# A change to a kernel

A Trainium2 kernel in Tile for eight cores. Each change is traced through the code before it is run; then its result is given, and at the end why.

## The inputs

From the reference program:

~~~python
kernel_name = 'mk_adj_preln_d4_adj_r2_d4028e'
~~~

The reference program's inputs, by name, type and shape, before any split over the cores:

~~~text
x: bfloat16 [3327, 256]
adj: bfloat16 [3327, 3327]
L0_gnn_W: bfloat16 [256, 256]
L0_gnn_a: bfloat16 [512, 1]
L0_gnn_wtrans: bfloat16 [512, 256]
L1_gnn_W: bfloat16 [256, 256]
L1_gnn_b: bfloat16 [256]
L2_gnn_weight: bfloat16 [256, 256]
L3_gnn_t: bfloat16 [1]
L3_gnn_weight: bfloat16 [256, 256]
~~~

## The kernel

This version passes the check below. Parts that the changes do not touch are left out, as marked.

~~~python
from contextlib import ExitStack
from concourse import bass, mybir
from concourse.masks import make_identity
ALU = mybir.AluOpType
ACT = mybir.ActivationFunctionType
AX = mybir.AxisListType
BF = mybir.dt.bfloat16
F32 = mybir.dt.float32
I32 = mybir.dt.int32
N = 3327
D = 256
OWN = 416
NT = 4
SZ = [112, 112, 96, 96]
OFF = [0, 112, 224, 320]
# ... lines 16 to 22 stand in the diff
GROUPS = [list(range(8))]
def input_shard_spec():
    return {}
def kernel(tc, ins, outs):
    nc = tc.nc
    x, adj, out = ins["x"], ins["adj"], outs[0]
    with (
        tc.sbuf_pool(name="sb", bufs=1) as sb,
        tc.sbuf_pool(name="wk", bufs=2) as wk,
        tc.psum_pool(name="ps", bufs=1) as ps,
    ):
        def acc_tile(t, shape, dt, nm):
            return ps.tile(shape, dt, name=nm, tag=f"acc{t}")
        def z_tile(shape, dt, nm):
            return ps.tile(shape, dt, name=nm, tag="z", bufs=2)
        def m_tile(shape, dt, nm):
            return ps.tile(shape, dt, name=nm, tag="m", bufs=2)
        def load_rows(eng, pid, dst, src, f, t):
            body = bass.AP(src, 0, [[NK * f, 128], [f, NK - 1], [1, f]])
            kn = KN[t] - (t == 3)
            rows = body[bass.ds(pid * 16, 16), K0[t]:K0[t] + kn, :].rearrange("p a f -> a p f")
            eng.dma_start(out=dst[0:16 * kn, t, 0:f], in_=rows)
            if t == 3:
                tail = bass.AP(src, (NK - 1) * f, [[NK * f, 127], [1, f]])
                last = (pid * OWN + (OWN - 1)) % N
                eng.dma_start(out=dst[80:95, t, 0:f], in_=tail[bass.ds(pid * 16, 15), :])
                eng.dma_start(out=dst[95:96, t, 0:f], in_=src[bass.ds(last, 1), :])
        front = ExitStack()
        front.enter_context(tc.manual_schedule())
        W0 = sb.tile([128, 2, D], BF, name="W0")
        abc = sb.tile([128, 2, D], BF, name="abc")
        xin = sb.tile([128, NT, D], BF, name="xin")
        A = sb.tile([128, NT, 3328], BF, name="A")
        warm = sb.tile([128, 512], BF, name="warm")
        idf = sb.tile([128, 128], F32, name="idf")
        idb = sb.tile([128, 128], BF, name="idb")
        epst = sb.tile([128, 1], F32, name="epst")
        m1t = sb.tile([128, 1], F32, name="m1t")
        onesA = sb.tile([128, 32], BF, name="onesA")
        U2B = sb.tile([128, NK, 32], BF, name="U2B")
        sel = sb.tile([128, 2], F32, name="sel")
        mv = sb.tile([128, NT, 2], F32, name="mv")
# ... lines 65 to 85 stand in the diff
        def keep_warm(n):
# ... lines 87 to 101 stand in the diff
        nc.gpsimd.affine_select(out=MP[:, NK - 1, 0:1], in_=MP[:, NK - 1, 0:1], compare_op=ALU.is_ge, fill=0.0, base=126, pattern=[[0, 1]], channel_multiplier=-1)
        class Exchange:
            def __init__(self, dst, w):
                self.dst, self.w = dst, w
                self.es = ExitStack()
                self.cc = self.es.enter_context(tc.collective(replica_groups=GROUPS, shared_outs=[dst[:]], sems=NT))
                self.inc = [0] * NT
            def view(self, t):
                return self.dst[:, K0[t]:K0[t] + KN[t], 0:self.w]
            def send(self, t, src):
                self.inc[t] = self.cc.remote_dma_broadcast_einops(
                    self.view(t), src[:SZ[t], 0:self.w], remote_sem=self.cc.sems[t],
                    repeat="R (a p) f -> S (R p) a f", sizes={"p": 16})
            def finish(self):
                for t in range(NT):
                    self.cc.wait_inc(self.cc.sems[t], self.inc[t], acquire=[self.view(t)])
# ... lines 118 to 141 stand in the diff
            nc.vector.bn_stats(out=st[:SZ[t]], in_=xin[:SZ[t], t, :])
            nc.vector.bn_aggr(out=mv[:SZ[t], t, :], in_=st[:SZ[t]])
# ... lines 144 to 278 stand in the diff
            Pn = sb.tile([128, 3328], BF, name="Pn")
            rm = sb.tile([128, 1], F32, name="rm")
# ... lines 281 to 291 stand in the diff
                    nc.vector.tensor_scalar(out=Xf[:s], in0=Xf[:s], scalar1=sgn, scalar2=None, op0=ALU.mult)
                    nc.vector.tensor_scalar(out=E[:s], in0=At, scalar1=0.0, scalar2=1.0, op0=ALU.is_gt, op1=ALU.subtract)
                    nc.vector.scalar_tensor_tensor(out=Xf[:s], in0=E[:s], scalar=1e30, in1=Xf[:s], op0=ALU.mult, op1=ALU.add)
                    nc.vector.tensor_reduce(out=rm[:s], in_=Xf[:s], axis=AX.X, op=ALU.max)
                    nc.vector.tensor_scalar(out=Xf[:s], in0=Xf[:s], scalar1=rm[:s], scalar2=None, op0=ALU.subtract)
                    nc.scalar.activation(out=Pn[:s], in_=Xf[:s], func=ACT.Exp)
                    nc.vector.scalar_tensor_tensor(out=Pn[:s], in0=At, scalar=0.0, in1=Pn[:s], op0=ALU.is_gt, op1=ALU.mult)
                    Pv = Pn[:s].rearrange("i (P k) -> i k P", k=NK)
                    for tj in range(NT):
# ... lines 301 to 315 stand in the diff
        W2r = sb.tile([128, 2, D], BF, name="W2r")
        nc.sync.dma_start(out=W2r[:], in_=ins["L2_gnn_weight"][:, :].rearrange("(b p) f -> p b f", p=128))
        W3 = sb.tile([128, 2, D], BF, name="W3")
        nc.sync.dma_start(out=W3[:], in_=ins["L3_gnn_weight"][:, :].rearrange("(b p) f -> p b f", p=128))
        b1 = sb.tile([128, D], BF, name="b1")
        nc.sync.dma_start(out=b1[:], in_=ins["L1_gnn_b"][:].unsqueeze(0).partition_broadcast(128))
        tsb = sb.tile([128, 1], BF, name="tsb")
        nc.sync.dma_start(out=tsb[:], in_=ins["L3_gnn_t"][:].unsqueeze(0).partition_broadcast(128))
        body0 = ExitStack()
        body0.enter_context(tc.manual_schedule())
        def spread(nm, pd):
            ds = wk.tile([128, OWN], F32, name="ds")
            nc.vector.tensor_copy(ds[:, 0:224], pd[:, 0:224])
            nc.scalar.copy(ds[:, 224:OWN], pd[:, 224:OWN])
            return ds
        def to_columns(nm, ds):
            pr = m_tile([128, NT, 2], F32, "pr" + nm)
            for t in range(NT):
                nc.tensor.matmul(pr[:SZ[t], t, :], lhsT=ds[:, OFF[t]:OFF[t] + SZ[t]], rhs=sel[:], start=True, stop=True)
            return pr
        def collect(nm, pr, res):
            nc.vector.tensor_copy(res[:112, 0:2, :], pr[:112, 0:2, :])
            nc.vector.tensor_copy(res[:96, 2:4, :], pr[:96, 2:4, :])
        rs = sb.tile([128, NT, 2], F32, name="rs")
        dsum = sb.tile([128, NT, 2], F32, name="dsum")
        lnd = sb.tile([128, NT], F32, name="lnd")
        neg = sb.tile([128, NT], F32, name="neg")
        dis = sb.tile([128, NT], F32, name="dis")
        rec = sb.tile([128, NT, 2], F32, name="rec")
        emp = sb.tile([128, NT], F32, name="emp")
        sg2 = sb.tile([128, 2, D], BF, name="sg2")
        Wd = sb.tile([128, 2, D], BF, name="Wd")
        ts = sb.tile([128, 1], F32, name="ts")
        omt = sb.tile([128, 1], F32, name="omt")
        cb = sb.tile([128, D], BF, name="cb")
        nc.gpsimd.memset(rs[:], 1.0)
        nc.gpsimd.memset(dsum[:], 1.0)
        accs = [acc_tile(t, [128, 4, SZ[t] + (SH if t == 0 else 0)], F32, f"y{t}") for t in range(NT)]
        Y0 = [SH, 0, 0, 0]
        def att(k, t):
            s = SZ[t]
            for sg, P, h in ((0, MP, rxA), (1, MM, hM)):
# ... lines 358 to 363 stand in the diff
            gp = wk.tile([128, 2, OWN], BF, name="gp", bufs=3)
# ... lines 365 to 384 stand in the diff
                scores(k0 + 2)
            nc.vector.tensor_tensor(out=MM[:, kk, SH:], in0=sws[k0][:], in1=PM[:, bass.ds(flag, 1), kk, SH:].rearrange("p o k i -> p (o k) i"), op=ALU.min)
            if k0 + 2 < NK:
                positive(k0 + 2)
            nc.vector.tensor_tensor(out=MP[:, kk, SH:], in0=gps[k0][:], in1=MP[:, kk, SH:], op=ALU.mult)
            if k0 + 2 < NK:
                positive(k0 + 3)
            if k0 < NK - TAIL:
# ... lines 393 to 420 stand in the diff
            nc.vector.bn_stats(out=st[:s], in_=xr[:s, t, :])
            m2 = wk.tile([128, 2], F32, name="m2", bufs=4)
            nc.vector.bn_aggr(out=m2[:s], in_=st[:s])
            return m2
        def norm_relu(t, m2, bias, dst):
            s = SZ[t]
            lv = wk.tile([128, 3], F32, name="lv")
            nc.scalar.activation(out=lv[:s, 0:1], in_=m2[:s, 1:2], func=ACT.Ln, bias=epst[:s])
            kw = {} if bias is None else {"bias": bias}
            nc.scalar.activation(out=lv[:s, 1:2], in_=lv[:s, 0:1], func=ACT.Exp, scale=-0.5, **kw)
            nc.vector.tensor_scalar(out=lv[:s, 2:3], in0=m2[:s, 0:1], scalar1=lv[:s, 1:2], scalar2=-1.0, op0=ALU.mult, op1=ALU.mult)
            nc.scalar.activation(out=dst, in_=xr[:s, t, :], func=ACT.Relu, scale=lv[:s, 1:2], bias=lv[:s, 2:3])
        def outgoing(nm):
            return wk.tile([128, D], BF, name=nm, tag="mine", bufs=8)
        zs, yts, m2s = {}, {}, {}
        def tail0(t, ks):
            for k in ks:
                att(k, t)
        def take0(t):
            s, y0 = SZ[t], Y0[t]
            yt = wk.tile([128, 4, 112], BF, name="yt")
            nc.scalar.copy(yt[:, 2:4, :s], accs[t][:, 2:4, y0:y0 + s])
            nc.vector.tensor_copy(yt[:, 0:2, :s], accs[t][:, 0:2, y0:y0 + s])
            yts[t] = yt
        def mean_row():
            hm = wk.tile([128, 2], BF, name="hm")
            nc.vector.tensor_scalar(out=hm[:], in0=accs[0][:, 0:2, 0], scalar1=1.0 / N, scalar2=None, op0=ALU.mult)
            pc = m_tile([128, D], F32, "pc")
            for b in range(2):
                nc.tensor.matmul(pc[:], lhsT=hm[:, b:b + 1].to_broadcast([128, 128]), rhs=Wd[:, b, :], start=(b == 0), stop=(b == 1))
            nc.scalar.copy(cb[:], pc[:])
        def project0(t):
            s, yt = SZ[t], yts[t]
            z = z_tile([128, 2, D], F32, "z0")
            dg = dgs[t]
            for sg in (1, 0):
                for b in range(2):
                    nc.tensor.matmul(z[:s, sg, :], lhsT=yt[:, 2 * sg + b, :s], rhs=Wt[:, 2 * sg + b, :], start=(b == 0), stop=(b == 1 and sg == 1), skip_group_check=True)
            nc.tensor.matmul(z[:s, 0, :], lhsT=dg[:s, :s], rhs=cb[:s, :], start=False, stop=True, skip_group_check=True)
            zs[t] = z
        def combine0(t):
            s, z = SZ[t], zs[t]
            u = wk.tile([128, D], F32, name="u")
            nc.scalar.activation(out=u[:s], in_=z[:s, 0, :], func=ACT.Identity, scale=rec[:s, t, 0:1], bias=1.0)
            zz = wk.tile([128, D], F32, name="zz")
            nc.vector.scalar_tensor_tensor(out=zz[:s], in0=z[:s, 1, :], scalar=rec[:s, t, 1:2], in1=u[:s], op0=ALU.mult, op1=ALU.add)
            m2s[t] = zz
        def elu0(t):
            s, zz = SZ[t], m2s[t]
# ... lines 470 to 476 stand in the diff
            norm_relu(t, m2s[t], lnd[:s, t:t + 1], m[:s, :])
            ex.send(t, m)
# ... lines 479 to 488 stand in the diff
        collect("d", prd, dsum)
        nc.vector.scalar_tensor_tensor(out=rec[:], in0=dsum[:], scalar=0.0, in1=dsum[:], op0=ALU.is_equal, op1=ALU.add)
        nc.vector.reciprocal(rec[:], rec[:])
        nc.vector.tensor_scalar(out=emp[:], in0=dsum[:, :, 0], scalar1=0.0, scalar2=None, op0=ALU.is_equal)
        dgs = []
        for t in range(NT):
            s = SZ[t]
            dg = wk.tile([128, 112], BF, name="dg", bufs=4)
            nc.gpsimd.tensor_scalar(out=dg[:s, :s], in0=idb[:s, :s], scalar1=emp[:s, t:t + 1], scalar2=None, op0=ALU.mult)
            dgs.append(dg)
        mean_row()
        tail0(1, early)
        project0(0)
        tail0(1, late)
        combine0(0)
        take0(1)
        elu0(0)
        tail0(2, early)
        project0(1)
        tail0(2, late)
        combine0(1)
        m2s[0] = stats(0)
        take0(2)
        elu0(1)
        final0(0)
        tail0(3, early)
        project0(2)
        tail0(3, late)
        combine0(2)
        m2s[1] = stats(1)
        take0(3)
        elu0(2)
        final0(1)
        project0(3)
        combine0(3)
        m2s[2] = stats(2)
        elu0(3)
        final0(2)
        m2s[3] = stats(3)
        final0(3)
        body0.close()
        ex.finish()
        def layer(nm, rx, finish, extra=None):
            ac = [acc_tile(t, [128, 2, 112], F32, f"{nm}{t}") for t in range(NT)]
            seen = set()
            def passes(tj, ti):
                s = SZ[ti]
                for k in range(K0[tj], K0[tj] + KN[tj]):
                    for b in range(2):
                        nc.tensor.matmul(ac[ti][:, b, :s], lhsT=rx[:, k, b * 128:(b + 1) * 128], rhs=T[:, k, OFF[ti]:OFF[ti] + s], start=(ti not in seen), stop=(k == K0[3] + KN[3] - 1), skip_group_check=True)
                        seen.add(ti)
            for ti in range(NT):
                passes(0, ti)
            passes(1, 0), passes(1, 1), passes(2, 0), passes(3, 0)
            if extra:
                for t in range(NT):
                    extra(t)
            passes(2, 1)
            finish(0, ac)
            passes(3, 1)
            passes(1, 2)
            finish(1, ac)
            passes(2, 2), passes(3, 2)
            passes(1, 3)
            finish(2, ac)
            passes(2, 3), passes(3, 3)
            finish(3, ac)
        def project(t, ac, W, extra=None):
            s = SZ[t]
            yt = wk.tile([128, 4, 112], BF, name="yt")
            if extra is None:
                nc.scalar.copy(yt[:, 0, :s], ac[t][:, 0, :s])
                nc.vector.tensor_copy(yt[:, 1, :s], ac[t][:, 1, :s])
            else:
                nc.vector.scalar_tensor_tensor(out=yt[:, 0:2, :s], in0=ac[t][:, :, :s], scalar=ts[:], in1=extra, op0=ALU.mult, op1=ALU.add)
            z = z_tile([128, D], F32, "z")
            for b in range(2):
                nc.tensor.matmul(z[:s, :], lhsT=yt[:, b, :s], rhs=W[:, b, :], start=(b == 0), stop=(b == 1))
            return z
        ex1 = Exchange(rxA, D)
        def finish1(t, ac):
            s = SZ[t]
            z = project(t, ac, W1)
            zz = wk.tile([128, D], F32, name="zz")
            nc.vector.scalar_tensor_tensor(out=zz[:s], in0=z[:s], scalar=dis[:s, t:t + 1], in1=b1[:s], op0=ALU.mult, op1=ALU.add)
            nc.vector.scalar_tensor_tensor(out=xr[:s, t, :], in0=zz[:s], scalar=0.0, in1=xr[:s, t, :], op0=ALU.max, op1=ALU.add)
            m2 = stats(t)
            m = outgoing("mine2")
            nc.vector.tensor_scalar(out=m[:s, :], in0=xr[:s, t, :], scalar1=m2[:s, 0:1], scalar2=None, op0=ALU.is_gt)
            ex1.send(t, m)
        layer("a1", rxB, finish1)
        ex1.finish()
        W2 = sb.tile([128, 2, D], BF, name="W2")
        pw2 = m_tile([128, 2, D], BF, "pw2")
        for ob in range(2):
            for db in range(2):
                nc.tensor.matmul(pw2[:, db, ob * 128:(ob + 1) * 128], lhsT=sg2[:, ob, db * 128:(db + 1) * 128], rhs=idb[:], is_transpose=True, start=True, stop=True)
        nc.scalar.copy(W2[:], pw2[:])
        ex2 = Exchange(rxB, D)
        mine3 = []
        def finish2(t, ac):
            s = SZ[t]
            z = project(t, ac, W2)
            nc.vector.scalar_tensor_tensor(out=xr[:s, t, :], in0=z[:s], scalar=0.0, in1=xr[:s, t, :], op0=ALU.max, op1=ALU.add)
# ... lines 593 to 595 left out
            ex2.send(t, m)
            mine3.append(m)
        layer("a2", rxA, finish2)
        ex2.finish()
        hT = [None] * NT
        def own_part(t):
            s = SZ[t]
            ph = m_tile([128, 2, 112], BF, "ph")
            for b in range(2):
                nc.tensor.matmul(ph[:, b, :s], lhsT=mine3[t][:s, b * 128:(b + 1) * 128], rhs=idb[:s, :s], is_transpose=True, start=True, stop=True)
            hT[t] = sb.tile([128, 2, 112], BF, name=f"hT{t}")
            nc.scalar.activation(out=hT[t][:, :, :s], in_=ph[:, :, :s], func=ACT.Copy, scale=omt[:])
        ex3 = Exchange(rxA, D)
        def finish3(t, ac):
            s = SZ[t]
            z = project(t, ac, W3, hT[t][:, :, :s])
            m = outgoing("mine4")
            nc.vector.tensor_tensor(out=m[:s, :], in0=z[:s], in1=xr[:s, t, :], op=ALU.add)
            ex3.send(t, m)
        layer("a3", rxB, finish3, own_part)
        ex3.finish()
        body = bass.AP(out, 0, [[NK * D, 128], [D, NK - 1], [1, D]])
        for t in range(NT):
            kn = KN[t] - (t == 3)
            nc.sync.dma_start(out=body[:, K0[t]:K0[t] + kn, :], in_=rxA[:, K0[t]:K0[t] + kn, 0:D])
        tail = bass.AP(out, (NK - 1) * D, [[NK * D, 127], [1, D]])
        nc.sync.dma_start(out=tail, in_=rxA[:127, NK - 1, 0:D])
~~~

## The check

Each version is built for the chip and then run in the instruction-level simulator with its race detector on. The run must end, and the outputs must be finite and agree with the reference within bounds. A version can fail by a data race, a semaphore race, a deadlock, NaN or inf, wrong values, a read of memory that it has not written, or a refusal by the build. The simulator fills memory that was never written with NaN and refuses most reads of bytes that still belong to an earlier tile. Tile gives a tile its slot at its first write; tiles of one tag take their slots in the order in which the code first writes them, while other ready work may be reordered; a deadlock over slots is found when the kernel is built.

## Change 1, to the kernel above

~~~diff
--- before.py
+++ after.py
@@ -16,7 +16,7 @@
 KN = [7, 7, 6, 6]
 K0 = [0, 7, 14, 20]
 NK = 26
-TAIL = 10
+TAIL = 8
 SH = 2
 PW = 416 + SH
 EPS = 1e-5
@@ -65,21 +65,23 @@
         T = sb.tile([128, NK, OWN], BF, name="T")
         PM = sb.tile([128, 2, NK, PW], BF, name="PM")
         MP, MM = PM[:, 0], PM[:, 1]
+        RX = sb.tile([128, 1 + NK, OWN], BF, name="RX")
+        rho = RX[:, 0, :]
         rxA = sb.tile([128, NK, D + 2], BF, name="rxA")
         rxB = sb.tile([128, NK, D], BF, name="rxB")
         hM = sb.tile([128, NK, D], BF, name="hM")
         nc.vector.memset(warm[:], 0.0)
         nc.gpsimd.memset(A[:, :, N:N + 1], 0.0)
+        nc.gpsimd.dma_start(out=W0[:], in_=ins["L0_gnn_W"][:, :].rearrange("(b p) f -> p b f", p=128))
+        nc.gpsimd.dma_start(out=abc[:], in_=ins["L0_gnn_a"][:, :].rearrange("(w f) o -> (o w) f", w=2).partition_broadcast(128))
         pid_s = nc.sync.partition_id()
-        nc.scalar.dma_start(out=W0[:], in_=ins["L0_gnn_W"][:, :].rearrange("(b p) f -> p b f", p=128))
-        nc.scalar.dma_start(out=abc[:], in_=ins["L0_gnn_a"][:, :].rearrange("(w f) o -> (o w) f", w=2).partition_broadcast(128))
         pid_a = nc.scalar.partition_id()
         pid_g = nc.gpsimd.partition_id()
         load_rows(nc.sync, pid_s, A, adj, N, 0)
         load_rows(nc.scalar, pid_a, xin, x, D, 1)
-        load_rows(nc.gpsimd, pid_g, xin, x, D, 3)
         load_rows(nc.sync, pid_s, xin, x, D, 0)
         load_rows(nc.scalar, pid_a, xin, x, D, 2)
+        load_rows(nc.gpsimd, pid_g, xin, x, D, 3)
         for t in range(1, NT):
             load_rows(nc.sync, pid_s, A, adj, N, t)
         nc.scalar.preload_act_table_set("natural_log_exp_and_others")
@@ -87,15 +89,13 @@
             w = z_tile([128, 512], F32, "warmup")
             for _ in range(n):
                 nc.tensor.matmul(w[:], lhsT=warm[:, 0:128], rhs=warm[:], start=True, stop=True)
-        keep_warm(4)
+        keep_warm(8)
         make_identity(nc, idf[:])
         nc.vector.memset(epst[:], EPS)
         nc.vector.memset(m1t[:], -1.0)
         nc.vector.memset(onesA[:], 0.0)
         nc.vector.memset(onesA[:, 0:1], 1.0)
         nc.vector.memset(mv[:], 1.0)
-        nc.vector.tensor_copy(idb[:], idf[:])
-        nc.vector.tensor_reduce(out=sel[:], in_=idf[:].rearrange("p (c m) -> p m c", m=32)[:, 0:2, :], axis=AX.X, op=ALU.add)
         nc.gpsimd.memset(U2B[:], 0.0)
         nc.gpsimd.memset(MP[:, :, 0:1], 1.0)
         nc.gpsimd.memset(MP[:, :, 1:2], 0.0)
@@ -118,24 +118,25 @@
                 self.es.close()
         def cols(t):
             return slice(SH + OFF[t], SH + OFF[t] + SZ[t])
-        def transposes(t, tj):
+        trs = {}
+        def transposes(t, tj, tag):
             s = SZ[t]
             At = A[:s, t, :].rearrange("i (P k) -> i k P", k=NK)
-            pt = acc_tile((NT * t + tj) % 4, [128, KN[tj], s], BF, f"tr{t}_{tj}")
+            alloc = {"z": z_tile, "m": m_tile}.get(tag) or (lambda *a: acc_tile(tag, *a))
+            pt = alloc([128, KN[tj], s], BF, f"tr{t}_{tj}")
             for a in range(KN[tj]):
                 nc.tensor.matmul(pt[:, a, :], lhsT=At[:, K0[tj] + a, :], rhs=idb[:s, :s], is_transpose=True, start=True, stop=True)
-            return pt
-        def evac(t, tj, pt, act):
+            trs[t, tj] = pt
+        def evac(t, tj, act=False):
             dst = T[:, K0[tj]:K0[tj] + KN[tj], OFF[t]:OFF[t] + SZ[t]]
             if act:
-                nc.scalar.copy(dst, pt[:])
+                nc.scalar.copy(dst, trs[t, tj][:])
             else:
-                nc.vector.tensor_copy(dst, pt[:])
-        def mask(t, tj, eng):
+                nc.vector.tensor_copy(dst, trs[t, tj][:])
+        def mask(t, tj, eng=None):
             ks = slice(K0[tj], K0[tj] + KN[tj])
-            eng.tensor_scalar(out=MP[:, ks, cols(t)], in0=T[:, ks, OFF[t]:OFF[t] + SZ[t]], scalar1=0.0, scalar2=None, op0=ALU.is_gt)
-        def strip_sum(pd, k, first, final, ones, src):
-            c = k % 4
+            (eng or nc.vector).tensor_scalar(out=MP[:, ks, cols(t)], in0=T[:, ks, OFF[t]:OFF[t] + SZ[t]], scalar1=0.0, scalar2=None, op0=ALU.is_gt)
+        def strip_sum(pd, c, first, final, ones, src):
             nc.tensor.matmul(pd[32 * c:32 * c + 32, :], lhsT=ones, rhs=src, start=first, stop=final, tile_position=(0, 32 * c), skip_group_check=True)
         def stat(t):
             st = wk.tile([128, 6], F32, name="st")
@@ -144,135 +145,114 @@
         lnv = sb.tile([128, NT], F32, name="lnv")
         rstd = sb.tile([128, NT], F32, name="rstd")
         nmr = sb.tile([128, NT], F32, name="nmr")
-        mine0 = [wk.tile([128, D + 2], BF, name="mine0", bufs=4) for _ in range(NT)]
+        mine0 = sb.tile([128, NT, D + 2], BF, name="mine0")
         wh1 = sb.tile([128, NT], F32, name="wh1")
         own2 = sb.tile([128, NT], F32, name="own2")
         wab = sb.tile([128, 2, D], F32, name="wab")
-        def normalise():
-            nc.scalar.activation(out=lnv[:], in_=mv[:, :, 1], func=ACT.Ln, bias=epst[:])
-            nc.scalar.activation(out=rstd[:], in_=lnv[:], func=ACT.Exp, scale=-0.5)
-            nc.vector.scalar_tensor_tensor(out=nmr[:], in0=mv[:, :, 0], scalar=-1.0, in1=rstd[:], op0=ALU.mult, op1=ALU.mult)
+        def inv_std(p):
+            nc.scalar.activation(out=lnv[:, p], in_=mv[:, p, 1], func=ACT.Ln, bias=epst[:])
+            nc.scalar.activation(out=rstd[:, p], in_=lnv[:, p], func=ACT.Exp, scale=-0.5)
+        def shift(p):
+            nc.vector.scalar_tensor_tensor(out=nmr[:, p], in0=mv[:, p, 0], scalar=-1.0, in1=rstd[:, p], op0=ALU.mult, op1=ALU.mult)
         def h0(t):
             s = SZ[t]
-            nc.scalar.activation(out=mine0[t][:s, 0:D], in_=xin[:s, t, :], func=ACT.Relu, scale=rstd[:s, t:t + 1], bias=nmr[:s, t:t + 1])
+            nc.scalar.activation(out=mine0[:s, t, 0:D], in_=xin[:s, t, :], func=ACT.Relu, scale=rstd[:s, t:t + 1], bias=nmr[:s, t:t + 1])
         def dot(t, w, out):
             s = SZ[t]
             junk = wk.tile([128, D], F32, name="junk")
-            nc.vector.tensor_tensor_reduce(out=junk[:s], in0=mine0[t][:s, 0:D], in1=wab[:s, w, :], scale=1.0, scalar=0.0, op0=ALU.mult, op1=ALU.add, accum_out=out[:s, t:t + 1])
-        def second(t):
-            s, m = SZ[t], mine0[t]
-            dot(t, 1, own2)
-            nc.vector.tensor_copy(m[:s, D:D + 1], own2[:s, t:t + 1])
-            nc.vector.tensor_tensor(out=m[:s, D + 1:D + 2], in0=own2[:s, t:t + 1], in1=m[:s, D:D + 1], op=ALU.subtract)
+            nc.vector.tensor_tensor_reduce(out=junk[:s], in0=mine0[:s, t, 0:D], in1=wab[:s, w, :], scale=1.0, scalar=0.0, op0=ALU.mult, op1=ALU.add, accum_out=out[:s, t:t + 1])
+        def split(p, s):
+            hi, lo = mine0[:s, p, D], mine0[:s, p, D + 1]
+            nc.vector.tensor_copy(hi, own2[:s, p])
+            nc.vector.tensor_tensor(out=lo, in0=own2[:s, p], in1=hi, op=ALU.subtract)
+        LO, HI = slice(0, 2), slice(2, 4)
         ex = Exchange(rxA, D + 2)
         wac = sb.tile([128, 2, 2], F32, name="wac")
         for b in range(2):
             for w in range(2):
                 junk = wk.tile([128, D], F32, name="junk")
                 nc.vector.tensor_tensor_reduce(out=junk[:], in0=W0[:, b, :], in1=abc[:, w, :], scale=1.0, scalar=0.0, op0=ALU.mult, op1=ALU.add, accum_out=wac[:, b, w:w + 1])
+        nc.vector.tensor_copy(idb[:], idf[:])
         for w in range(2):
             pw = m_tile([128, D], F32, "pw")
             for b in range(2):
                 nc.tensor.matmul(pw[:, b * 128:(b + 1) * 128], lhsT=wac[:, b, w:w + 1].to_broadcast([128, 128]), rhs=idf[:], start=True, stop=True)
             nc.scalar.copy(wab[:, w, :], pw[:])
+        for tj in range(4):
+            transposes(0, tj, tj)
+        pn = z_tile([128, 2], F32, "pn")
+        for w in range(2):
+            for b in range(2):
+                wcol = wac[:, b, w:w + 1]
+                nc.tensor.matmul(pn[:, w:w + 1], lhsT=wcol.to_broadcast([128, 128]), rhs=wcol, start=(w == 0 and b == 0), stop=(b == 1), skip_group_check=True)
         nrm = sb.tile([128, 2], F32, name="nrm")
-        lg = sb.tile([128, 2], F32, name="lg")
+        lim = sb.tile([128, 1], F32, name="lim")
+        fast = sb.tile([128, 1], F32, name="fast")
+        sc = sb.tile([128, 4], F32, name="sc")
         fl = sb.tile([1, 1], I32, name="fl")
-        flf = sb.tile([1, 1], F32, name="flf")
-        for w in range(2):
-            junk = wk.tile([128, D], F32, name="junka")
-            nc.scalar.activation(out=junk[:], in_=wab[:, w, :], func=ACT.Square, accum_out=nrm[:, w:w + 1])
-        keep_warm(3)
         xr = sb.tile([128, NT, D], F32, name="xr")
-        def residual(t):
-            nc.gpsimd.tensor_scalar(out=xr[:SZ[t], t, :], in0=xin[:SZ[t], t, :], scalar1=1.0, scalar2=None, op0=ALU.subtract)
-        p0 = [transposes(0, tj) for tj in range(4)]
+        stat(0), stat(1)
+        inv_std(LO)
+        evac(0, 0)
+        shift(LO)
+        h0(0), h0(1)
+        stat(2), stat(3)
+        inv_std(HI)
+        nc.vector.tensor_copy(nrm[:], pn[:])
+        shift(HI)
+        h0(2), h0(3)
+        nc.vector.scalar_tensor_tensor(out=lim[:], in0=nrm[:, 0:1], scalar=0.64, in1=nrm[:, 1:2], op0=ALU.mult, op1=ALU.add)
+        nc.vector.tensor_reduce(out=sel[:], in_=idf[:].rearrange("p (c m) -> p m c", m=32)[:, 0:2, :], axis=AX.X, op=ALU.add)
+        nc.vector.tensor_scalar(out=fast[:], in0=lim[:], scalar1=9.57, scalar2=None, op0=ALU.is_le)
+        dot(0, 1, own2)
+        nc.vector.tensor_scalar(out=fl[:], in0=fast[0:1], scalar1=0.5, scalar2=None, op0=ALU.is_lt)
+        dot(1, 1, own2)
+        split(LO, 112)
+        for j, c in enumerate((-0.8, -0.2, 0.2)):
+            nc.gpsimd.tensor_scalar(out=sc[:, j:j + 1], in0=fast[:], scalar1=c, scalar2=None, op0=ALU.mult)
+        nc.gpsimd.tensor_scalar(out=sc[:, 3:4], in0=fast[:], scalar1=200.0, scalar2=-200.0, op0=ALU.mult, op1=ALU.add)
+        mask(0, 0, nc.gpsimd)
+        ex.send(0, mine0[:, 0])
+        ex.send(1, mine0[:, 1])
+        evac(0, 1)
+        transposes(1, 0, 0)
+        dot(2, 1, own2)
+        dot(3, 1, own2)
+        split(HI, 96)
+        ex.send(2, mine0[:, 2])
+        ex.send(3, mine0[:, 3])
+        mask(0, 1, nc.gpsimd)
+        evac(0, 2, True), evac(0, 3, True)
+        for tj in range(1, 4):
+            transposes(1, tj, tj)
+        flag = nc.values_load(fl[0:1, 0:1], min_val=0, max_val=1)
+        evac(1, 0)
         for t in range(NT):
-            stat(t)
-        residual(0), residual(1)
-        nc.vector.tensor_scalar(out=lg[:], in0=nrm[:], scalar1=1e-12, scalar2=1e12, op0=ALU.max, op1=ALU.min)
-        evac(0, 0, p0[0], True)
-        evac(0, 1, p0[1], True)
-        normalise()
-        evac(0, 2, p0[2], False)
-        evac(0, 3, p0[3], False)
-        mask(0, 0, nc.gpsimd)
-        for t in range(NT):
-            h0(t)
-        second(0)
-        second(1)
-        ex.send(0, mine0[0])
-        ex.send(1, mine0[1])
-        residual(2), residual(3)
-        second(2)
-        second(3)
-        ex.send(2, mine0[2])
-        ex.send(3, mine0[3])
-        mask(0, 1, nc.gpsimd)
-        mask(0, 2, nc.gpsimd)
-        nc.scalar.activation(out=lg[:], in_=lg[:], func=ACT.Ln)
-        nc.scalar.activation(out=lg[:], in_=lg[:], func=ACT.Exp, scale=0.5)
-        p1 = [transposes(1, tj) for tj in range(4)]
-        for tj in range(3):
-            evac(1, tj, p1[tj], True)
-        dot(0, 0, wh1)
-        dot(1, 0, wh1)
-        nc.vector.scalar_tensor_tensor(out=flf[:], in0=lg[0:1, 0:1], scalar=0.8, in1=lg[0:1, 1:2], op0=ALU.mult, op1=ALU.add)
-        nc.vector.tensor_scalar(out=flf[:], in0=flf[:], scalar1=70.0 / 16.0, scalar2=None, op0=ALU.is_le)
-        nc.vector.tensor_scalar(out=fl[:], in0=flf[:], scalar1=0.5, scalar2=None, op0=ALU.is_lt)
-        evac(1, 3, p1[3], False)
-        dot(2, 0, wh1)
-        dot(3, 0, wh1)
-        flag = nc.values_load(fl[0:1, 0:1], min_val=0, max_val=1)
-        mask(0, 3, nc.vector)
-        for tj in range(4):
-            mask(1, tj, nc.vector)
+            dot(t, 0, wh1)
         ex.finish()
-        p2 = [transposes(2, tj) for tj in range(4)]
-        for tj in range(3):
-            evac(2, tj, p2[tj], True)
         w1bc = sb.tile([128, OWN], F32, name="w1bc")
-        rho = sb.tile([128, OWN], BF, name="rho")
         pb = m_tile([128, OWN], F32, "pb")
         for t in range(NT):
             s = SZ[t]
             nc.tensor.matmul(pb[:, OFF[t]:OFF[t] + s], lhsT=wh1[:s, t:t + 1].to_broadcast([s, 128]), rhs=idf[:s, :s], start=True, stop=True)
-        evac(2, 3, p2[3], False)
-        for tj in range(4):
-            mask(2, tj, nc.vector)
-        p3 = [transposes(3, tj) for tj in range(4)]
+        transposes(2, 0, 0)
+        mask(1, 0)
+        evac(1, 1)
+        evac(1, 2, True), evac(1, 3, True)
         nc.scalar.copy(w1bc[:], pb[:])
-        evac(3, 0, p3[0], True)
-        evac(3, 1, p3[1], False)
-        mask(3, 1, nc.vector)
-        mask(3, 0, nc.vector)
-        evac(3, 2, p3[2], True)
-        evac(3, 3, p3[3], False)
-        mask(3, 3, nc.vector)
-        mask(3, 2, nc.vector)
-        nc.scalar.activation(out=rho[:], in_=w1bc[:], func=ACT.Exp, scale=0.8)
-        pdr = m_tile([128, OWN], F32, "pdr")
-        for k in range(NK):
-            strip_sum(pdr, k, k < 4, k >= NK - 4, onesA[:], T[:, k, :])
-        wh2 = sb.tile([128, NK], F32, name="wh2")
-        nw2 = sb.tile([128, NK], F32, name="nw2")
-        v1 = sb.tile([128, NK], F32, name="v1")
-        v2 = sb.tile([128, NK], F32, name="v2")
-        u2 = sb.tile([128, NK], F32, name="u2")
-        l8 = sb.tile([128, NK], F32, name="l8")
-        l2 = sb.tile([128, NK], F32, name="l2")
-        nc.vector.tensor_tensor(out=wh2[:], in0=rxA[:, :, D], in1=rxA[:, :, D + 1], op=ALU.add)
-        nc.scalar.activation(out=U2B[:, :, 1], in_=wh2[:], func=ACT.Exp, scale=-0.2)
-        nc.scalar.activation(out=v1[:], in_=wh2[:], func=ACT.Exp)
-        nc.scalar.activation(out=v2[:], in_=wh2[:], func=ACT.Exp, scale=0.2)
-        nc.vector.tensor_scalar(out=nw2[:], in0=wh2[:], scalar1=-0.8, scalar2=None, op0=ALU.mult)
-        nc.vector.tensor_copy(u2[:], U2B[:, :, 1])
-        nc.vector.tensor_scalar(out=l8[:], in0=wh2[:], scalar1=0.8, scalar2=None, op0=ALU.mult)
-        nc.vector.tensor_scalar(out=l2[:], in0=wh2[:], scalar1=0.2, scalar2=None, op0=ALU.mult)
+        transposes(2, 1, 1)
+        transposes(2, 2, "m")
+        evac(2, 0)
+        mask(2, 0)
+        evac(2, 1, True)
+        transposes(2, 3, "m")
+        nc.scalar.activation(out=rho, in_=w1bc[:], func=ACT.Exp, scale=0.8)
         Wt = sb.tile([128, 4, D], BF, name="Wt")
         nc.gpsimd.memset(Wt[:, :, 0:1], 0.0)
         front.close()
         with tc.If(flag > 0):
+            wh2s = sb.tile([128, NK], F32, name="wh2s")
+            nc.vector.tensor_tensor(out=wh2s[:], in0=rxA[:, :, D], in1=rxA[:, :, D + 1], op=ALU.add)
             E = rxB[:].rearrange("p k f -> p (k f)").bitcast(F32)
             Xf = hM[:].rearrange("p k f -> p (k f)").bitcast(F32)
             X = Xf.rearrange("p (P k) -> p P k", k=NK)
@@ -281,11 +261,11 @@
             for t in range(NT):
                 s = SZ[t]
                 At = A[:s, t, :]
-                for sgn, dst in ((1.0, MP), (-1.0, MM)):
+                for sgn, dst in ((1.0, RX[:, 1:, OFF[t]:OFF[t] + s]), (-1.0, MM[:, :, cols(t)])):
                     for k in range(0, NK, 2):
                         pz = z_tile([128, 2, 128], F32, "pz")
                         for d in range(2):
-                            nc.tensor.matmul(pz[:, d, :], lhsT=wh2[:, k + d:k + d + 1].to_broadcast([128, 128]), rhs=idf[:], start=True, stop=True)
+                            nc.tensor.matmul(pz[:, d, :], lhsT=wh2s[:, k + d:k + d + 1].to_broadcast([128, 128]), rhs=idf[:], start=True, stop=True)
                         nc.scalar.copy(X[:, :, k:k + 2].rearrange("p P k -> p k P"), pz[:])
                     nc.vector.tensor_scalar(out=E[:s], in0=Xf[:s], scalar1=wh1[:s, t:t + 1], scalar2=None, op0=ALU.add)
                     nc.vector.scalar_tensor_tensor(out=Xf[:s], in0=E[:s], scalar=0.2, in1=E[:s], op0=ALU.mult, op1=ALU.max)
@@ -301,15 +281,7 @@
                         pz = z_tile([128, KN[tj], s], BF, "pzb")
                         for a in range(KN[tj]):
                             nc.tensor.matmul(pz[:, a, :], lhsT=Pv[:, K0[tj] + a, :], rhs=idb[:s, :s], is_transpose=True, start=True, stop=True)
-                        nc.vector.tensor_copy(dst[:, K0[tj]:K0[tj] + KN[tj], cols(t)], pz[:])
-            nc.vector.memset(l8[:], 0.0)
-            nc.vector.memset(l2[:], 0.0)
-            nc.vector.memset(w1bc[:], 0.0)
-            nc.vector.memset(nw2[:], 0.0)
-            nc.vector.memset(rho[:], 0.0)
-            nc.vector.memset(v2[:], 1.0)
-            nc.vector.memset(u2[:], 1.0)
-            nc.vector.memset(U2B[:, :, 1], 1.0)
+                        nc.vector.tensor_copy(dst[:, K0[tj]:K0[tj] + KN[tj], :], pz[:])
         nc.sync.dma_start(out=Wt[:], in_=ins["L0_gnn_wtrans"][:, :].rearrange("(b p) f -> p b f", p=128))
         W1 = sb.tile([128, 2, D], BF, name="W1")
         nc.sync.dma_start(out=W1[:], in_=ins["L1_gnn_W"][:, :].rearrange("(b p) f -> p b f", p=128))
@@ -358,6 +330,18 @@
                 lo = 0 if (t == 0 and sg == 0) else Y0[t]
                 for b in range(2):
                     nc.tensor.matmul(accs[t][:, 2 * sg + b, lo:Y0[t] + s], lhsT=h[:, k, b * 128:(b + 1) * 128], rhs=P[:, k, SH + OFF[t] - Y0[t] + lo:SH + OFF[t] + s], start=(k == 0 and b == 0 and sg == 0), stop=(k == NK - 1), skip_group_check=True)
+        wh2 = sb.tile([128, NK], F32, name="wh2")
+        nw2 = sb.tile([128, NK], F32, name="nw2")
+        v1 = sb.tile([128, NK], F32, name="v1")
+        v2 = sb.tile([128, NK], F32, name="v2")
+        u2 = sb.tile([128, NK], F32, name="u2")
+        def factors(ks):
+            nc.vector.tensor_tensor(out=wh2[:, ks], in0=rxA[:, ks, D], in1=rxA[:, ks, D + 1], op=ALU.add)
+            nc.scalar.activation(out=U2B[:, ks, 1], in_=wh2[:, ks], func=ACT.Exp, scale=sc[:, 1:2])
+            nc.scalar.activation(out=v1[:, ks], in_=wh2[:, ks], func=ACT.Exp, scale=fast[:])
+            nc.scalar.activation(out=v2[:, ks], in_=wh2[:, ks], func=ACT.Exp, scale=sc[:, 2:3], bias=sc[:, 3:4])
+            nc.vector.tensor_scalar(out=nw2[:, ks], in0=wh2[:, ks], scalar1=sc[:, 0:1], scalar2=None, op0=ALU.mult)
+            nc.vector.tensor_copy(u2[:, ks], U2B[:, ks, 1])
         sws, gps = {}, {}
         def scores(k0):
             sw = wk.tile([128, 2, OWN], BF, name="sw", bufs=3)
@@ -365,20 +349,30 @@
             sws[k0], gps[k0] = sw, gp
             for d in range(2):
                 k = k0 + d
-                nc.scalar.activation(out=sw[:, d, :], in_=w1bc[:], func=ACT.Exp, scale=-0.8, bias=nw2[:, k:k + 1])
-                if k % 8 == 3:
+                nc.scalar.activation(out=sw[:, d, :], in_=w1bc[:], func=ACT.Exp, scale=sc[:, 0:1], bias=nw2[:, k:k + 1])
+                if k % 3 == 2 and k > 6:
                     nc.scalar.activation(out=hM[:, k, :], in_=rxA[:, k, 0:D], func=ACT.Copy, scale=u2[:, k:k + 1])
                 else:
                     nc.gpsimd.tensor_scalar(out=hM[:, k, :], in0=rxA[:, k, 0:D], scalar1=u2[:, k:k + 1], scalar2=None, op0=ALU.mult)
-                if k % 8 == 5:
-                    rl = wk.tile([128, OWN], F32, name="rl")
-                    nc.scalar.activation(out=rl[:], in_=w1bc[:], func=ACT.Relu, scale=0.8, bias=l8[:, k:k + 1])
-                    nc.scalar.activation(out=gp[:, d, :], in_=rl[:], func=ACT.Exp, bias=l2[:, k:k + 1])
         def positive(k):
-            if k % 8 != 5:
-                nc.vector.tensor_scalar(out=gps[k - k % 2][:, k % 2, :], in0=rho[:], scalar1=v1[:, k:k + 1], scalar2=v2[:, k:k + 1], op0=ALU.mult, op1=ALU.max)
+            nc.vector.tensor_scalar(out=gps[k - k % 2][:, k % 2, :], in0=RX[:, bass.ds(flag * (k + 1), 1), :].rearrange("p o i -> p (o i)"), scalar1=v1[:, k:k + 1], scalar2=v2[:, k:k + 1], op0=ALU.mult, op1=ALU.max)
+        def row_sums(k0):
+            for d in range(2):
+                strip_sum(pdd, d, k0 == 0, k0 + 2 == NK, onesA[:], MP[:, k0 + d, SH:])
+            for d in range(2):
+                strip_sum(pdd, 2 + d, k0 == 0, k0 + 2 == NK, U2B[:, k0 + d, :], MM[:, k0 + d, SH:])
+        def degrees(ks):
+            for k in ks:
+                strip_sum(pdr, k % 4, k < 4, k >= NK - 4, onesA[:], T[:, k, :])
+        factors(slice(0, 7))
+        transposes(3, 0, "z")
+        evac(3, 0)
+        mask(3, 0)
+        transposes(3, 1, "z")
         scores(0)
         positive(0), positive(1)
+        evac(3, 1, True)
+        mask(1, 1)
         for k0 in range(0, NK, 2):
             kk = slice(k0, k0 + 2)
             if k0 + 2 < NK:
@@ -393,28 +387,51 @@
                 for k in (k0, k0 + 1):
                     for t in range(NT):
                         att(k, t)
+            if k0 == 0:
+                evac(2, 2, True)
+                factors(slice(7, NK))
+                mask(2, 1), mask(3, 1)
+                transposes(3, 2, "z")
+            if k0 == 2:
+                evac(3, 2, True)
+                transposes(3, 3, "z")
+                mask(0, 2)
             if k0 == 4:
+                evac(2, 3, True)
+                mask(1, 2)
+                pdd = m_tile([128, OWN], F32, "pdd")
+            if k0 == 6:
+                evac(3, 3, True)
+                mask(2, 2)
+                pdr = m_tile([128, OWN], F32, "pdr")
+                for j in range(0, 8, 2):
+                    row_sums(j)
+                mask(3, 2)
+                degrees(range(0, 13))
+            if k0 == 8:
+                mask(0, 3)
+                degrees(range(13, NK))
+            if k0 == 10:
+                mask(1, 3), mask(2, 3)
                 dsr = spread("r", pdr)
-            if k0 == 6:
+            if k0 == 12:
+                mask(3, 3)
                 prr = to_columns("r", dsr)
-            if k0 == 10:
+            if 8 <= k0 < NK - TAIL:
+                row_sums(k0)
+            if k0 == 16:
                 collect("r", prr, rs)
                 nc.vector.tensor_scalar(out=lnd[:], in0=rs[:, :, 0], scalar1=1e-30, scalar2=None, op0=ALU.max)
                 nc.vector.tensor_scalar(out=neg[:], in0=rs[:, :, 0], scalar1=0.0, scalar2=-1e30, op0=ALU.is_le, op1=ALU.mult)
                 nc.scalar.mul(Wt[:, 2:4, :], Wt[:, 2:4, :], -1.0)
                 nc.scalar.activation(out=lnd[:], in_=lnd[:], func=ACT.Ln)
                 nc.scalar.activation(out=sg2[:], in_=W2r[:], func=ACT.Sign)
-            if k0 == 14:
+            if k0 == 20:
                 nc.vector.scalar_tensor_tensor(out=lnd[:], in0=lnd[:], scalar=-0.5, in1=neg[:], op0=ALU.mult, op1=ALU.add)
                 nc.scalar.activation(out=dis[:], in_=lnd[:], func=ACT.Exp)
                 nc.vector.tensor_tensor(out=Wd[:], in0=Wt[:, 0:2, :], in1=Wt[:, 2:4, :], op=ALU.add)
         nc.gpsimd.tensor_copy(ts[:], tsb[:])
         nc.gpsimd.tensor_scalar(out=omt[:], in0=ts[:], scalar1=-1.0, scalar2=1.0, op0=ALU.mult, op1=ALU.add)
-        pdd = m_tile([128, OWN], F32, "pdd")
-        def row_sums(ks):
-            for k in ks:
-                strip_sum(pdd, k, k < 4, False, onesA[:], MP[:, k, SH:])
-                strip_sum(pdd, k, False, k >= NK - 4, U2B[:, k, :], MM[:, k, SH:])
         def stats(t):
             s = SZ[t]
             st = wk.tile([128, 6], F32, name="st")
@@ -470,7 +487,7 @@
             ez = wk.tile([128, D], F32, name="ez")
             nc.scalar.activation(out=ez[:s], in_=zz[:s], func=ACT.Exp, bias=m1t[:s])
             nc.vector.scalar_tensor_tensor(out=zz[:s], in0=ez[:s], scalar=1.0, in1=zz[:s], op0=ALU.min, op1=ALU.max)
-            nc.vector.tensor_tensor(out=xr[:s, t, :], in0=zz[:s], in1=xr[:s, t, :], op=ALU.add)
+            nc.vector.scalar_tensor_tensor(out=xr[:s, t, :], in0=zz[:s], scalar=-1.0, in1=xin[:s, t, :], op0=ALU.add, op1=ALU.add)
         def final0(t):
             s = SZ[t]
             m = outgoing("mine1")
@@ -479,10 +496,9 @@
         ex = Exchange(rxB, D)
         half = NK - TAIL // 2
         early, late = range(NK - TAIL, half), range(half, NK)
-        row_sums(range(0, half))
-        tail0(0, early)
-        row_sums(late)
-        tail0(0, late)
+        for k0 in range(NK - TAIL, NK, 2):
+            row_sums(k0)
+            tail0(0, (k0, k0 + 1))
         dsd = spread("d", pdd)
         prd = to_columns("d", dsd)
         take0(0)
~~~

### Trace

1. Hunks in order.
   - `TAIL` 10→8.
   - `RX` [128, 27, 416] BF added, `rho` becomes `RX[:, 0, :]`. `W0`/`abc` loads move to gpsimd.
   - `keep_warm(8)`. `idb` and `sel` are written later.
   - `transposes` and `strip_sum` take explicit tags or strips (tags z, m, acc0–3).
   - `mine0` becomes one sb tile. The norm moves to PSUM tile `pn` (tag z). `fast`, `lim`, `sc` are new and `residual` goes.
   - The If block writes `RX[:, 1:]` and `MM`, with new `wh2s`; its resets go.
   - `factors`, `row_sums`, `degrees` are interleaved into the loop with `pdd`, `pdr` (tag m).
   - `elu0` reads `xin` instead of a preloaded `xr`.

2. `pn`: does the accumulation keep both columns? Only w=0, b=0 has `start`, which clears the bank's bits. Column 0 then adds b=1. Column 1 is overwritten at b=0, since its bit is clear, and adds b=1. Both hold squared norms on all partitions. By the square inequality 0.64·n1+n2 ≤ 9.57 implies 0.8·a+b ≤ 70/16 (19.14/2 = 9.57). `fast` is 0 or 1 and `fl` its complement.

3. Slow path: do neutral factors replace the deleted memsets? With `fast`=0, `sc[:,0:3]`=0 and `sc[:,3]`=-200. So `nw2`=0, `sw`=exp(0)=1, `v1`=1, `v2`=exp(-200), about 0, and `u2`=1. `positive` reads row `flag * (k + 1)`, at most 26 of 27 rows, written in the If for all four t. On the fast path the row is 0, `rho`, written by `nc.scalar.activation(out=rho, ...)`. Unwritten rows of `RX` are never read.

4. Masks before use. k0=0 needs tj=0: `mask(0, 0, nc.gpsimd)`, `mask(1, 0)`, `mask(2, 0)`, `mask(3, 0)` all stand before the loop. k0=6 reaches k=7 (tj=1): the last two come at k0=0. k0=14 needs tj=2: set at k0=2, 4, 6, 6. k0=20 needs tj=3: 8, 10, 10, 12. Each mask's `T` block is evacuated first; the latest, `evac(3, 3, True)`, is at k0=6. Closed.

5. `factors(slice(0, 7))` precedes `scores(0)`. At k0=0, `scores(2)` needs k=2,3; at k0=2, k=4,5; at k0=4, k=6,7, and `factors(slice(7, NK))` was issued at k0=0. Every index exists in time, and `ex.finish()` stands before the first `rxA` read.

6. Can tag m run out of its two slots? First writes in order: pw, pw, pb, tr2_2, tr2_3, pdd, pdr, prr, prd, pc, then pw2 and four ph. tr2_2 is drained at k0=0 and tr2_3 at k0=4, before pdd and pdr start at k0=6. pdr is read by `spread` at k0=10, so prr at k0=12 has a free slot while pdd stays open. Tile allocates from the free pool, so pdd's slot need not be the one taken. prr ends at k0=16 and prd follows. No cycle is visible.

7. Tag z and acc. tr3_0 and tr3_1 are drained before the loop; tr3_2 is written at k0=0 and drained at k0=2, tr3_3 drained at k0=6. acc0 holds tr0_0, tr1_0, tr2_0, each evacuated before the next. acc1 ends with tr2_1, acc2 and acc3 with tr1_2, tr1_3, all drained before the first `att`. Banks are 2+2+4=8.

8. `strip_sum` for pdd: strips 0,1 hold `onesA` sums (row 0), strips 2,3 hold `U2B` sums (row 1). `sel` sums rows equal mod 32, so column 0 gets the first and column 1 the second. Each strip starts at k0=0 and ends at k0=24. Each strip is its own quadrant, and the Trainium skill's PSUM page says one `first_mm` clears only the quadrants written. Coverage: j=0,2,4,6 at k0=6, then 8 to 16 in the loop, then 18 to 24 after it. Complete.

9. The tail: `half`=22, early is 18–21, late 22–25; the loop does 0–17. `elu0` forms zz-1+xin, the same value as before. `mine0` halves are disjoint between sends and `split(HI, 96)`. Nothing here breaks.

10. Space. `RX` adds 22464 bytes per partition, less 832 for the old `rho`; growth is not small. Sum of sb:
    - W0, abc, xin, A, warm, idf, idb: 1024+1024+2048+26624+1024+512+256 = 32512.
    - onesA 64, U2B 1664 → 34240.
    - T 21632 → 55872; PM 2·26·418·2 = 43472 → 99344; RX 22464 → 121808.
    - rxA 13416, rxB 13312, hM 13312 → 161848.
    - mine0 2064, wab 2048, xr 4096, w1bc 1664, Wt 2048 → 173768.
    - Pn 6656 → 180424.
    - W1, W2r, W3 3072, b1 512 → 184008.
    - sg2, Wd 2048, cb 512, W2 1024, four hT 1792 → 189384.
    - Small tiles: six of 104 bytes and about 26 of at most 32 bytes, roughly 1400 → about 190800.

11. Sum of wk, by name times bufs: ds 1664·2 = 3328; junk 2048; sw 4992; gp 4992; mine 4096; yt 1792; u, zz, ez 6144; dg 896; st, m2, lv, hm about 300. That is about 28600. Together about 219400 bytes.

12. The limit: the Trainium skill's SBUF page gives 224 KiB less 16 KiB descriptor scratch, about 208 KiB, or 212992 bytes. The total exceeds it by about 6400 bytes. Does the same sum fit the version before? Subtract 21632, add rl 3328 and junka 2048: about 203100, which fits with about 9900 to spare. So the count does not contradict the passing code.

13. Could something lower the new total? sb has `bufs=1` and every large name is its own tag, and here slots are shared only within one tag. `mine0` merely moved between pools at 2064 bytes. `Pn` sits inside the If but still in `sb`. rxB and hM are already reused as `E` and `Xf` through bitcast, so no extra is counted for them. The small-tile estimate is under 2 KiB in all and cannot absorb 6 KiB.

14. Operand legality: `scale=fast[:]` and `sc[:, j]` are [128,1] fp32 pointers on ScalarE. The gpsimd ops touch only SBUF. PSUM reads in `nrm` and the evacs are on VectorE or ScalarE. Nothing illegal.

15. Weighing: dataflow, slots and arithmetic trace clean; the riskiest new access, the dynamic `RX` read, closes with `flag * (k + 1)`. The one open fault is the SBUF total, about 219400 bytes against 212992, which would be met at build time before anything runs. The forecast is a build refusal for lack of space, with the doubt resting on the exact usable size.

Verdict before the run: the build refuses it (chance of passing: 36 in 100).

### Result

The version was refused by the build.

~~~text
ValueError: Not enough space for pool "wk" with 27.9375 kb per partition, max_allocated=0 in MemoryType.SB. There was 21.28125 kb per partition left
Pool allocated at kernel.py:39
~~~

## Trying a fix

Steps 10 to 12 found this fault: `wk` asks 27.9375 KB where `sb`, grown by `RX`, leaves 21.28125, a shortage of 6816 bytes. `Pn` can take 6656 from dead `E` bytes in `rxB`; dropping the second `ds` buffer gives 1664, and `RX` stays.

~~~diff
--- before.py
+++ after.py
@@ -257,5 +257,5 @@
             Xf = hM[:].rearrange("p k f -> p (k f)").bitcast(F32)
             X = Xf.rearrange("p (P k) -> p P k", k=NK)
-            Pn = sb.tile([128, 3328], BF, name="Pn")
+            Pn = rxB[:].rearrange("p k f -> p (k f)")[:, 0:3328]
             rm = sb.tile([128, 1], F32, name="rm")
             for t in range(NT):
@@ -297,5 +297,5 @@
         body0.enter_context(tc.manual_schedule())
         def spread(nm, pd):
-            ds = wk.tile([128, OWN], F32, name="ds")
+            ds = wk.tile([128, OWN], F32, name="ds", bufs=1)
             nc.vector.tensor_copy(ds[:, 0:224], pd[:, 0:224])
             nc.scalar.copy(ds[:, 224:OWN], pd[:, 224:OWN])
~~~

The patch frees 8320 bytes against 6816, leaving 1504. `E` is last read before `Exp` writes `Pn`, and its next write waits for the transposes. The first `ds` is read at k0=12, before the second is written. The risks are the aliased view inside the If and a fault that the refusal hid, most likely in the interleaved slots of tag m, where `prr` must take the slot of `pdr`. A pass is likelier than not. Chance of passing: 73 in 100.

The patched version passed the check.

The pass confirms that the two savings close the shortage and that the slots of tag m build; the patched version was not run on a chip. The patch cures the fault and keeps the whole change. It gives up the second `ds` buffer, whose two uses do not overlap. Neither edit was tested alone, and by the count either by itself falls short. No output shows whether the check's inputs took the `If` arm, so the soundness of the overlaid `Pn` there rests on the order of the printed lines.

## Why change 1 failed

The rule is that the slots of `sb` and `wk` stand in SBUF side by side for the whole kernel, so their sum has to fit the about 208 KiB per partition that the Trainium skill's SBUF page gives for trn2. A tile allocated inside the `If` still counts in `sb`. Before the change `rho` alone stood where `RX` stands now, which left room for `Pn` as a tile of its own.

On a chip. The build refuses this version, so no program exists and nothing reaches a chip.

The trace in hindsight. The forecast was right. Steps 10 to 12 decided it: `sb` in bytes, then `wk`, against 212992. Recounted, step 10's running sum to 189384 holds. Step 11's "about 28600" is 28608: 28288 for the large names, and 320 if the ten small slots take 32 bytes each.

Step 12's "exceeds it by about 6400 bytes" is low by some 400, since the message's shortage is 6816. With the limit at about 212,800, the 21792 bytes left put `sb` at about 191000 and not at step 10's "about 190800", so the total "about 219400" in steps 11 and 15 is low by as much.

The message prints what is left and not the usable size, but that remainder and step 10's count of `sb` together come within some 400 bytes of 212992. The patched version shows that the slot order of steps 6 and 7 builds. The count rests on printed tiles; the left-out lines were not needed.

To carry over. When a change adds a large tile or more buffers, add up all SBUF pools that are open together in bytes per partition, each tag's largest tile times its `bufs`, including tiles allocated inside an `If` arm, and compare with about 208 KiB on trn2. Where tiles are overlaid to regain space, check that the last read of one precedes the first write of the other, and in a loop also that the first is written again only after the last read of the second.
